# A change to a kernel

A Trainium2 kernel in Tile for eight cores. Each change is traced through the code before it is run; then its result is given, and at the end why.

## The reference

~~~python
import numpy as np
import jax
import jax.numpy as jnp
def _softmax(x, axis=-1):
    return jax.nn.softmax(x, axis=axis)
def _gelu(x):
    return jax.nn.gelu(x, approximate=True)
def _silu(x):
    return jax.nn.silu(x)
def _sigmoid(x):
    return jax.nn.sigmoid(x)
def _layernorm(x, axis=-1, eps=1e-5):
    m = jnp.mean(x, axis=axis, keepdims=True)
    v = jnp.var(x, axis=axis, keepdims=True)
    return (x - m) / jnp.sqrt(v + eps)
def _scatter_add(tgt, idx, src, axis=0):
    return tgt.at[idx].add(src)
def _segment_sum(src, seg, n):
    return jax.ops.segment_sum(src, seg, n)
kernel_name = 'mk_adj_resnorm_d1_adj_1024_4cbaf3'
def setup_float32(seed: int = 0):
    np.random.seed(seed)
    _w = jnp.asarray
    def _rec_inputs():
        import jax
        import jax.numpy as jnp
        _gk = jax.random.key(0)
        x = -0.0002928 + 1 * jax.random.normal(jax.random.fold_in(_gk, 1), (4096, 1024), jnp.float32)
        _w = (1.0 + jnp.arange(4096, dtype=jnp.float32)) ** -0.5
        _w = _w / _w.mean()
        _pij = jnp.clip(0.0078125 * _w[:, None] * _w[None, :], 0.0, 1.0)
        _a = jax.random.uniform(jax.random.fold_in(_gk, 2), (4096, 4096)) < _pij
        _af = _a.astype(jnp.float32)
        adj = _af
        return x, adj
    x, adj = _rec_inputs()
    def _L0_gnn_setup():
        import jax, jax.numpy as jnp
        import numpy as np
        N = 4096
        D_IN = 1024
        H = 16
        DH = D_IN // H
        ALPHA = 0.2
        MASK_VAL = -65500.0
        key = jax.random.key(0)
        ks = jax.random.split(key, 7)
        x = jax.random.normal(ks[0], (N, D_IN), dtype=jnp.float32)
        adj = jax.random.randint(ks[1], (N, N), 0, 2).astype(jnp.float32)
        s = 1.0 / np.sqrt(D_IN)
        W_seq = jax.random.normal(ks[2], (D_IN, D_IN), dtype=jnp.float32) * s
        a1 = jax.random.normal(ks[3], (DH,), dtype=jnp.float32) / np.sqrt(DH)
        a2 = jax.random.normal(ks[4], (DH,), dtype=jnp.float32) / np.sqrt(DH)
        W_out = jax.random.normal(ks[5], (D_IN, D_IN), dtype=jnp.float32) * s
        b_out = jax.random.normal(ks[6], (D_IN,), dtype=jnp.float32) * 0.01
        return {'x': x, 'adj': adj, 'W_seq': W_seq, 'a1': a1, 'a2': a2, 'W_out': W_out, 'b_out': b_out}
    _L0_gnn_all = _L0_gnn_setup()
    _L0_gnn_in = {k: v for k, v in _L0_gnn_all.items() if k in ('W_seq', 'a1', 'a2', 'W_out', 'b_out', )}
    del _L0_gnn_all
    return {
        "x": x,
        "adj": adj,
        "L0_gnn_W_seq": _L0_gnn_in["W_seq"],
        "L0_gnn_a1": _L0_gnn_in["a1"],
        "L0_gnn_a2": _L0_gnn_in["a2"],
        "L0_gnn_W_out": _L0_gnn_in["W_out"],
        "L0_gnn_b_out": _L0_gnn_in["b_out"],
    }
def reference_float32(x, adj, L0_gnn_W_seq, L0_gnn_a1, L0_gnn_a2, L0_gnn_W_out, L0_gnn_b_out):
    import jax
    import jax.numpy as jnp
    def _L0_gnn_ref(x, adj, W_seq, a1, a2, W_out, b_out):
        import jax, jax.numpy as jnp
        import numpy as np
        N = 4096
        D_IN = 1024
        H = 16
        DH = D_IN // H
        ALPHA = 0.2
        MASK_VAL = -65500.0
        seq = (x @ W_seq).reshape(N, H, DH)
        score1 = jnp.einsum('nhd,d->hn', seq, a1)
        score2 = jnp.einsum('nhd,d->hn', seq, a2)
        scores = score1[:, :, None] + score2[:, None, :]
        scores = jax.nn.leaky_relu(scores, negative_slope=ALPHA)
        scores = scores + (1.0 - adj)[None, :, :] * MASK_VAL
        attn = jax.nn.softmax(scores, axis=-1)
        hidden = jnp.einsum('hij,jhd->ihd', attn, seq).reshape(N, D_IN)
        hidden = hidden @ W_out + b_out
        return jax.nn.elu(hidden)
    x = _layernorm(x + _L0_gnn_ref(x, adj, L0_gnn_W_seq, L0_gnn_a1, L0_gnn_a2, L0_gnn_W_out, L0_gnn_b_out), axis=-1)
    return x
_drawn_inputs = setup_float32
def setup_float32(seed=0):
    import zlib
    import numpy as np
    out = dict(_drawn_inputs(seed))
    spreads = {}
    factors = {'L0_gnn_b_out': 6.155}
    for name, (base, spread) in spreads.items():
        noise = np.random.default_rng([zlib.crc32(name.encode()), seed]).standard_normal(out[name].shape)
        drawn = base * np.exp(spread * noise) if base else spread * noise
        out[name] = jnp.asarray(drawn.astype(out[name].dtype))
    for name, factor in factors.items():
        out[name] = (out[name] * factor).astype(out[name].dtype)
    return out
def setup_inputs():
    return {k: jnp.asarray(v).astype(jnp.bfloat16) for k, v in setup_float32(0).items()}
def reference(**inputs):
    out = reference_float32(**{k: v.astype(jnp.float32) for k, v in inputs.items()})
    return jax.tree.map(lambda v: v.astype(jnp.bfloat16), out)
~~~

## The kernel

This version passes the check below.

~~~python
from contextlib import ExitStack
from concourse import bass, mybir
from concourse import replica_groups as RG
from concourse.libnrt import PhysicalAddress, get_dma_mask_from_physical
from concourse.masks import make_identity
A = mybir.ActivationFunctionType
O = mybir.AluOpType
AX = mybir.AxisListType
BF = mybir.dt.bfloat16
F32 = mybir.dt.float32
P = 128
H = 16
DH = 64
E1 = 65
NG = 4
HG = H // NG
VW = HG * E1
GW = 4 * (VW + HG) + 2 * (VW + HG)
def input_shard_spec():
    return {"adj": (("core_a", "core_b", "hbm"), None)}
def kernel(tc, ins, outs):
    nc = tc.nc
    x, adj = ins["x"], ins["adj"]
    wseq, wout = ins["L0_gnn_W_seq"], ins["L0_gnn_W_out"]
    a1, a2, bout = ins["L0_gnn_a1"], ins["L0_gnn_a2"], ins["L0_gnn_b_out"]
    out = outs[0]
    groups = [list(range(8))]
    es = ExitStack()
    with es:
        keep = es.enter_context(tc.sbuf_pool(name="keep", bufs=1))
        ident = keep.tile([P, P], BF, name="ident")
        make_identity(nc, ident[:])
        xs = keep.tile([P, 4, 1024], BF, name="xs")
        ones = keep.tile([1, P], BF, name="ones")
        R16 = keep.tile([P, 4, H], BF, name="R16")
        s1k = keep.tile([P, 4, H], F32, name="s1k")
        Wa = keep.tile([P, NG, 8, 8], BF, name="Wa")
        hidT = keep.tile([P, 8, 512], BF, name="hidT")
        adjD = keep.tile([P, 4, 5, 512], BF, name="adjD")
        adjX = keep.tile([P, 4, 3, 512], BF, name="adjX")
        An = keep.tile([P, 4, 4, 3, P], BF, name="An")
        Vs = [keep.tile([P, 8, GW], BF, name=f"V{g}") for g in range(NG)]
        rpool = es.enter_context(tc.sbuf_pool(name="rpool", bufs=3))
        psR = es.enter_context(tc.psum_pool(name="psR", bufs=1))
        nc.vector.memset(ones[:], 1.0)
        def vviews(g):
            full = Vs[g][:]
            V = full[:, :, 0:4 * VW].rearrange("p r (t h e) -> p r t h e", t=4, e=E1)
            o = 4 * VW
            C = full[:, :, o:o + 4 * HG].rearrange("p r (t h) -> p r t h", t=4)
            o += 4 * HG
            nC = full[:, :, o:o + 2 * HG].rearrange("p r (t h) -> p r t h", t=2)
            o += 2 * HG
            Vp = full[:, :, o:o + 2 * VW].rearrange("p r (t h e) -> p r t h e", t=2, e=E1)
            return V, C, nC, Vp
        def make_R(h):
            pr = psR.tile([P, 512], F32, name="pr")
            for t in range(4):
                nc.tensor.matmul(pr[:, t * P:(t + 1) * P], R16[:, t, h:h + 1].broadcast_to([P, P]), ident[:], start=True, stop=True)
            rb = rpool.tile([P, 512], BF, name="rb")
            nc.scalar.copy(rb[:], pr[:])
            return rb
        with (
            tc.sbuf_pool(name="pre", bufs=1) as pre,
            tc.sbuf_pool(name="prem", bufs=1) as prem,
            tc.psum_pool(name="psT", bufs=3) as psT,
            tc.psum_pool(name="psS", bufs=3) as psS,
            tc.psum_pool(name="psW", bufs=1) as psW,
        ):
            stg = [pre.tile([P, 4, 5, P], BF, name=f"stg{q}") for q in range(4)]
            W = pre.tile([P, NG, 8, 256], BF, name="W")
            abd = pre.tile([P, 2, 2], BF, name="abd")
            Bf = pre.tile([P, 4, H], F32, name="Bf")
            xT = hidT
            WT = adjD[:].rearrange("p q j i -> p (q j i)")[:, 0:8192].rearrange("p (c k) -> p c k", c=8)
            wv = wseq.rearrange("(k p) c -> p k c", p=P)
            pid = nc.sync.partition_id()
            for g in (0, 1, 2):
                nc.scalar.dma_start(out=W[:, g], in_=wv[:, :, g * 256:(g + 1) * 256])
            nc.vector.memset(abd[:], 0.0)
            for w, aw in ((0, a1), (1, a2)):
                for hh in range(2):
                    nc.gpsimd.dma_start(out=abd[hh * DH:(hh + 1) * DH, hh, w:w + 1], in_=aw[:, None])
            for t in range(0, 4, 2):
                nc.sync.dma_start(out=xs[:, t:t + 2, :], in_=x[bass.ds(pid * 512 + t * P, 2 * P), :].rearrange("(t p) c -> p t c", p=P))
            nc.sync.dma_start(out=W[:, 3], in_=wv[:, :, 768:1024])
            adv = adj.rearrange("(t p) (q c) -> p t q c", p=P, q=4)
            def load_adj(q):
                st = stg[q]
                nc.sync.dma_start(out=An[:, :, q, 0:2, :].rearrange("p t j c -> p t (j c)"), in_=adv[:, :, q, 0:256])
                nc.sync.dma_start(out=st[:, :, 0:2, :].rearrange("p t j c -> p t (j c)"), in_=adv[:, :, q, 256:512])
                nc.sync.dma_start(out=An[:, :, q, 2, :], in_=adv[:, :, q, 512:640])
                nc.sync.dma_start(out=st[:, :, 2:5, :].rearrange("p t j c -> p t (j c)"), in_=adv[:, :, q, 640:1024])
            for q in range(4):
                load_adj(q)
            flip = [0]
            def pcopy(dst, src):
                flip[0] ^= 1
                if flip[0]:
                    nc.scalar.copy(dst, src)
                else:
                    nc.vector.tensor_copy(dst, src)
            psw = psW.tile([P, 8, 8, 4], F32, name="psw")
            def make_Wa(g):
                for c2 in range(2):
                    pt = psT.tile([P, 8, P], BF, name="pt")
                    for k in range(8):
                        nc.tensor.transpose(pt[:, k, :], W[:, g, k, c2 * P:(c2 + 1) * P], ident[:])
                    c = g * 2 + c2
                    pcopy(WT[:, c, :].rearrange("p (k j) -> p k j", k=8), pt[:])
                    for k in range(8):
                        nc.tensor.matmul(psw[:, k, c, :], WT[:, c, k * P:(k + 1) * P], abd[:].rearrange("p a b -> p (a b)"), start=True, stop=True)
                nc.vector.tensor_copy(Wa[:, g], psw[:, :, 2 * g:2 * g + 2, :].rearrange("p k c j -> p k (c j)"))
            Bp = pre.tile([P, 2, H], F32, name="Bp")
            mines = []
            def scores(g):
                pssc = psS.tile([P, 4, HG, 2], F32, name="ps")
                for t in range(4):
                    for k in range(8):
                        nc.tensor.matmul(pssc[:, t].rearrange("p h w -> p (h w)"), xT[:, k, t * P:(t + 1) * P], Wa[:, g, k, :], start=(k == 0), stop=(k == 7))
                s1v = pssc[:, :, :, 0]
                s2v = pssc[:, :, :, 1]
                hs = slice(g * HG, (g + 1) * HG)
                mine = prem.tile([P, GW], BF, name=f"mine{g % 2}")
                Vm = mine[:, 0:4 * VW].rearrange("p (t h e) -> p t h e", t=4, e=E1)
                o = 4 * VW
                Cm = mine[:, o:o + 4 * HG].rearrange("p (t h) -> p t h", t=4)
                o += 4 * HG
                nCm = mine[:, o:o + 2 * HG].rearrange("p (t h) -> p t h", t=2)
                o += 2 * HG
                Vp = mine[:, o:o + 2 * VW].rearrange("p (t h e) -> p t h e", t=2, e=E1)
                nc.scalar.activation(Bf[:, :, hs], s2v, A.Exp)
                nc.scalar.activation(Bp[:, :, hs], s2v[:, 0:2], A.Exp, scale=0.2)
                nc.scalar.activation(Cm, s2v, A.Exp, scale=-0.8)
                nc.scalar.copy(Vm[:, :, :, DH], Bf[:, :, hs])
                nc.scalar.copy(Vp[:, :, :, DH], Bp[:, :, hs])
                nc.gpsimd.tensor_scalar(nCm, Cm[:, 0:2, :], -1.0, None, op0=O.mult)
                nc.scalar.activation(R16[:, :, hs], s1v, A.Exp, scale=0.8)
                nc.scalar.copy(s1k[:, :, hs], s1v)
                return mine, Vm, Vp, hs
            make_Wa(0)
            for t in range(4):
                pt = psT.tile([P, 8, P], BF, name="pt")
                for k in range(8):
                    nc.tensor.transpose(pt[:, k, :], xs[:, t, k * P:(k + 1) * P], ident[:])
                pcopy(xT[:, :, t * P:(t + 1) * P], pt[:])
            def adjT(q):
                st = stg[q]
                for dst, src, n in ((adjD[:, q, 0:2], st[:, :, 0:2, :], 2), (adjD[:, q, 2:4], st[:, :, 2:4, :], 2),
                                    (adjD[:, q, 4:5], st[:, :, 4:5, :], 1), (adjX[:, q, 0:2], An[:, :, q, 0:2, :], 2),
                                    (adjX[:, q, 2:3], An[:, :, q, 2:3, :], 1)):
                    pt = psT.tile([P, 2, 4, P], BF, name="pt")
                    for jj in range(n):
                        for t in range(4):
                            nc.tensor.transpose(pt[:, jj, t, :], src[:, t, jj, :], ident[:])
                    pcopy(dst.rearrange("p a (t i) -> p a t i", t=4), pt[:, 0:n])
            rbs = {}
            incs = []
            with tc.collective(replica_groups=groups, shared_outs=[v[:] for v in Vs], sems=NG) as cc:
                for g in range(NG):
                    if g == 1:
                        for g1 in range(1, NG):
                            make_Wa(g1)
                        for q in range(2):
                            adjT(q)
                        rbs[0] = make_R(0)
                        rbs[1] = make_R(1)
                    mine, Vm, Vp, hs = scores(g)
                    for th in range(2):
                        ps = psS.tile([P, 2, HG, DH], F32, name="ps")
                        for t2 in range(2):
                            t = th * 2 + t2
                            for k in range(8):
                                nc.tensor.matmul(
                                    ps[:, t2].rearrange("p h e -> p (h e)"), xT[:, k, t * P:(t + 1) * P],
                                    W[:, g, k, :], start=(k == 0), stop=(k == 7))
                        tsl = slice(th * 2, th * 2 + 2)
                        nc.vector.tensor_tensor(
                            Vm[:, tsl, :, 0:DH], ps[:], Bf[:, tsl, hs, None].broadcast_to([P, 2, HG, DH]), op=O.mult)
                        if th == 0:
                            nc.vector.tensor_tensor(
                                Vp[:, :, :, 0:DH], ps[:], Bp[:, :, hs, None].broadcast_to([P, 2, HG, DH]), op=O.mult)
                    incs.append(cc.remote_dma_broadcast_einops(Vs[g][:], mine[:], remote_sem=cc.sems[g], repeat="R p f -> S p R f"))
                    if g == 1:
                        for q in range(2, 4):
                            adjT(q)
                for g in range(NG):
                    cc.wait_inc(cc.sems[g], incs[g], acquire=[Vs[g][:]])
        with (
            tc.sbuf_pool(name="work", bufs=4, reuse_waits="tile") as work,
            tc.sbuf_pool(name="xw", bufs=6, reuse_waits="tile") as xw,
            tc.psum_pool(name="psA", bufs=2, reuse_waits="tile") as psA,
            tc.psum_pool(name="psX", bufs=3, reuse_waits="tile") as psX,
            tc.psum_pool(name="psH", bufs=2, reuse_waits="tile") as psH,
        ):
            for h in range(H):
                g, hh = divmod(h, HG)
                V, C, nC, Vp = vviews(g)
                rb = rbs[h] if h in rbs else make_R(h)
                dg = work.tile([P, 4, P], BF, name="dg")
                nc.vector.tensor_tensor(dg[:], rb[:].rearrange("p (t i) -> p t i", t=4), ident[:, None, :].broadcast_to([P, 4, P]), op=O.mult)
                acc = psA.tile([P, 4, E1], F32, name="acc")
                state = {"n": 0}
                total = 44 * 4
                def mm(stat, mov):
                    for ib in range(4):
                        n = state["n"]
                        state["n"] += 1
                        nc.tensor.matmul(acc[:, ib, :], stat[:, ib * P:(ib + 1) * P], mov, start=(n == 0), stop=(n == total - 1))
                late = []
                for q in range(4):
                    xt = []
                    for xi, (r, t) in enumerate(((2 * q, 0), (2 * q, 1), (2 * q + 1, 0))):
                        rm = psX.tile([P, 512], F32, name="rm")
                        for ib in range(4):
                            nc.tensor.matmul(rm[:, ib * P:(ib + 1) * P], An[:, ib, q, xi, :], dg[:, ib, :], start=True, stop=True)
                        Tx = xw.tile([P, 512], BF, name="Tx")
                        nc.scalar.activation(Tx[:], rm[:], A.Relu, bias=nC[:, r, t, hh:hh + 1])
                        xt.append((Tx, r, t, xi))
                    T = work.tile([P, 5, 512], BF, name="T")
                    dj = ((2 * q + 1, 2), (2 * q + 1, 3), (2 * q, 2), (2 * q, 3), (2 * q + 1, 1))
                    slots = (3, 4, 0, 1, 2)
                    for (r, t), s in zip(dj, slots):
                        nc.vector.tensor_scalar(T[:, s, :], rb[:], C[:, r, t, hh:hh + 1], None, op0=O.max)
                        if s == 4:
                            nc.gpsimd.tensor_tensor(T[:, 3:5], T[:, 3:5], adjD[:, q, 3:5], op=O.mult)
                    nc.vector.tensor_tensor(T[:, 0:3], T[:, 0:3], adjD[:, q, 0:3], op=O.mult)
                    for Tx, r, t, xi in xt:
                        mm(adjX[:, q, xi, :], Vp[:, r, t, hh, :])
                    for r, t, s in ((2 * q, 2, 0), (2 * q, 3, 1), (2 * q + 1, 1, 2)):
                        mm(T[:, s, :], V[:, r, t, hh, :])
                    for Tx, r, t, xi in xt:
                        mm(Tx[:], V[:, r, t, hh, :])
                    for a in late:
                        mm(*a)
                    late = [(T[:, s, :], V[:, 2 * q + 1, t, hh, :]) for t, s in ((2, 3), (3, 4))]
                for a in late:
                    mm(*a)
                rec = work.tile([P, 4], F32, name="rec")
                nc.vector.reciprocal(rec[:], acc[:, :, DH])
                if h % 2 == 0:
                    hid = work.tile([P, 4, 2, DH], BF, name="hid")
                for ib in range(4):
                    nc.scalar.activation(hid[:, ib, h % 2, :], acc[:, ib, 0:DH], A.Copy, scale=rec[:, ib:ib + 1])
                if h % 2 == 1:
                    ph = psH.tile([P, 4, P], BF, name="ph")
                    for ib in range(4):
                        nc.tensor.transpose(ph[:, ib, :], hid[:, ib].rearrange("p a e -> p (a e)"), ident[:])
                    nc.scalar.copy(hidT[:, h // 2, :], ph[:].rearrange("p t i -> p (t i)"))
        with (
            tc.sbuf_pool(name="tail", bufs=2) as tail,
            tc.psum_pool(name="psO", bufs=2) as psO,
        ):
            bo = tail.tile([1, 1024], BF, name="bo")
            nc.sync.dma_start(out=bo[:], in_=bout[None, :])
            wo = Vs[0][:].rearrange("p r f -> p (r f)")[:, 0:8192].rearrange("p (k c) -> p k c", k=8)
            nc.sync.dma_start(out=wo, in_=wout.rearrange("(k p) c -> p k c", p=P))
            ob = adjX[:].rearrange("p q j i -> p (q j i)")[:, 0:4096].rearrange("p (t c) -> p t c", t=4)
            Gs = [Vs[g][:].rearrange("p r f -> p (r f)")[:, 0:8192].rearrange("p (r c) -> p r c", r=8) for g in (1, 2, 3)]
            Gs.append(adjD[:].rearrange("p q j i -> p (q j i)")[:, 0:8192].rearrange("p (r c) -> p r c", r=8))
            mh = tail.tile([P, 1], F32, name="mh")
            nc.gpsimd.memset(mh[:], -0.5)
            for ib in range(4):
                po = psO.tile([P, 2, 512], F32, name="po")
                for c in range(2):
                    nc.tensor.matmul(po[:, c, :], ones[:], bo[:, c * 512:(c + 1) * 512], start=True, stop=False)
                    for k in range(8):
                        nc.tensor.matmul(po[:, c, :], hidT[:, k, ib * P:(ib + 1) * P], wo[:, k, c * 512:(c + 1) * 512], start=False, stop=(k == 7))
                pof = po[:].rearrange("p a b -> p (a b)")
                ex = tail.tile([P, 1024], BF, name="ex")
                z = tail.tile([P, 1024], F32, name="z")
                st = tail.tile([P, 2, 6], F32, name="st")
                mv_ = tail.tile([P, 2], F32, name="mv_")
                sd = tail.tile([P, 1], F32, name="sd")
                rs = tail.tile([P, 1], F32, name="rs")
                nm = tail.tile([P, 1], F32, name="nm")
                nc.scalar.activation(ex[:], pof, A.Exp)
                nc.vector.scalar_tensor_tensor(z[:], pof, 0.0, xs[:, ib, :], op0=O.max, op1=O.add)
                nc.vector.scalar_tensor_tensor(z[:], ex[:], 1.0, z[:], op0=O.min, op1=O.add)
                for c in range(2):
                    nc.vector.bn_stats(out=st[:, c, :], in_=z[:, c * 512:(c + 1) * 512])
                nc.vector.bn_aggr(out=mv_[:], in_=st[:])
                nc.vector.tensor_scalar(sd[:], mv_[:, 1:2], 1e-5, None, op0=O.add)
                nc.gpsimd.tensor_tensor(rs[:], sd[:], mh[:], op=O.pow)
                nc.vector.scalar_tensor_tensor(nm[:], mv_[:, 0:1], -1.0, rs[:], op0=O.mult, op1=O.mult)
                nc.scalar.activation(ob[:, ib, :], z[:], A.Identity, scale=rs[:], bias=nm[:])
            ov = out.rearrange("(r t p) c -> p r t c", p=P, t=4)
            with tc.collective(replica_groups=groups, shared_outs=Gs, sems=4) as cc:
                for arm in tc.SwitchCoreId([mybir.EngineType.Pool], n=128):
                    rank = arm.logical % 8
                    base = arm.logical - rank
                    tgt = RG.logical_to_physical_core_id(base, arm.node_id_4)
                    pa = PhysicalAddress.from_phys(tgt, node_id=arm.node_id_4)
                    if rank == 0:
                        cc.wait_entry_barrier(synchronizes=Gs)
                        tot = 0
                        for r in range(1, 8):
                            src = RG.logical_to_physical_core_id(base + r, arm.node_id_4)
                            tot += get_dma_mask_from_physical(src, tgt).bit_count()
                        for ib in range(4):
                            cc.wait_inc(cc.sems[ib], tot, acquire=[Gs[ib]])
                    else:
                        mask = get_dma_mask_from_physical(arm.pa.phys, tgt)
                        for ib in range(4):
                            cc.remote_dma(Gs[ib][:, rank, :], ob[:, ib, :], remote_sem=cc.sems[ib], pid=pa.pnc, routing_id=pa.rid, dma_engine_mask=mask)
            n = 0
            for ib in range(4):
                for r in range(8):
                    src = ob[:, ib, :] if r == 0 else Gs[ib][:, r, :]
                    (nc.sync if n % 2 == 0 else nc.scalar).dma_start(out=ov[:, r, ib, :], in_=src)
                    n += 1
~~~

## The check

Each version is built for the chip and then run in the instruction-level simulator with its race detector on. The run must end, and the outputs must be finite and agree with the reference within bounds. A version can fail by a data race, a semaphore race, a deadlock, NaN or inf, wrong values, a read of memory that it has not written, or a refusal by the build. The simulator fills memory that was never written with NaN and refuses most reads of bytes that still belong to an earlier tile. Tile gives a tile its slot at its first write; tiles of one tag take their slots in the order in which the code first writes them, while other ready work may be reordered; a deadlock over slots is found when the kernel is built. The race detector takes semaphore waits and drains, with what follows from them, as order. Queue order serves between TensorE's matmuls and transposes, except in the row-tile case below; on another engine it does not order a compute instruction's write after an earlier compute instruction's read, whatever the distance. It also counts as data races, when nothing orders them, two engines on one PSUM bank and 32-partition quadrant, reads included; two matmuls from different row tiles of one tiling mode into one bank and quadrant; and two Pool instructions in which different Q7 cores both read or both write the same 16 partitions, the cores being counted from each operand's start partition. A wait on an engine's compute instruction covers its earlier compute instructions. Most reads of SBUF or PSUM bytes last written under another tensor's name are refused, padding included.

## Change 1, to the kernel above

~~~diff
--- before.py
+++ after.py
@@ -30,18 +30,35 @@
         keep = es.enter_context(tc.sbuf_pool(name="keep", bufs=1))
         ident = keep.tile([P, P], BF, name="ident")
         make_identity(nc, ident[:])
-        xs = keep.tile([P, 4, 1024], BF, name="xs")
         ones = keep.tile([1, P], BF, name="ones")
         R16 = keep.tile([P, 4, H], BF, name="R16")
         s1k = keep.tile([P, 4, H], F32, name="s1k")
+        Bf = keep.tile([P, 4, H], F32, name="Bf")
+        Bp = keep.tile([P, 2, H], F32, name="Bp")
+        abd = keep.tile([P, 2, 2], BF, name="abd")
         Wa = keep.tile([P, NG, 8, 8], BF, name="Wa")
         hidT = keep.tile([P, 8, 512], BF, name="hidT")
         adjD = keep.tile([P, 4, 5, 512], BF, name="adjD")
         adjX = keep.tile([P, 4, 3, 512], BF, name="adjX")
         An = keep.tile([P, 4, 4, 3, P], BF, name="An")
         Vs = [keep.tile([P, 8, GW], BF, name=f"V{g}") for g in range(NG)]
+        Vf = [v[:].rearrange("p r f -> p (r f)") for v in Vs]
+        W = Vf[3][:, 0:8192].rearrange("p (g k c) -> p g k c", g=NG, k=8)
+        stg = [Vf[3][:, 8192:10752]] + [Vf[2][:, i * 2560:(i + 1) * 2560] for i in range(3)]
+        stg = [v.rearrange("p (t j c) -> p t j c", t=4, j=5) for v in stg]
+        xs = Vf[2][:, 7680:11776].rearrange("p (t c) -> p t c", t=4)
         rpool = es.enter_context(tc.sbuf_pool(name="rpool", bufs=3))
-        psR = es.enter_context(tc.psum_pool(name="psR", bufs=1))
+        body = ExitStack()
+        prem = body.enter_context(tc.sbuf_pool(name="prem", bufs=1))
+        work = body.enter_context(tc.sbuf_pool(name="work", bufs=4, reuse_waits="tile"))
+        xw = body.enter_context(tc.sbuf_pool(name="xw", bufs=6, reuse_waits="tile"))
+        psA = body.enter_context(tc.psum_pool(name="psA", bufs=2, reuse_waits="tile"))
+        psX = body.enter_context(tc.psum_pool(name="psX", bufs=6, reuse_waits="tile"))
+        def bank():
+            px = psX.tile([P, 512], F32, name="px")
+            return px[:]
+        def bbank():
+            return bank().bitcast(BF).rearrange("p (k c) -> p k c", k=8)
         nc.vector.memset(ones[:], 1.0)
         def vviews(g):
             full = Vs[g][:]
@@ -54,33 +71,23 @@
             Vp = full[:, :, o:o + 2 * VW].rearrange("p r (t h e) -> p r t h e", t=2, e=E1)
             return V, C, nC, Vp
         def make_R(h):
-            pr = psR.tile([P, 512], F32, name="pr")
+            pr = bank()
             for t in range(4):
                 nc.tensor.matmul(pr[:, t * P:(t + 1) * P], R16[:, t, h:h + 1].broadcast_to([P, P]), ident[:], start=True, stop=True)
             rb = rpool.tile([P, 512], BF, name="rb")
             nc.scalar.copy(rb[:], pr[:])
             return rb
-        with (
-            tc.sbuf_pool(name="pre", bufs=1) as pre,
-            tc.sbuf_pool(name="prem", bufs=1) as prem,
-            tc.psum_pool(name="psT", bufs=3) as psT,
-            tc.psum_pool(name="psS", bufs=3) as psS,
-            tc.psum_pool(name="psW", bufs=1) as psW,
-        ):
-            stg = [pre.tile([P, 4, 5, P], BF, name=f"stg{q}") for q in range(4)]
-            W = pre.tile([P, NG, 8, 256], BF, name="W")
-            abd = pre.tile([P, 2, 2], BF, name="abd")
-            Bf = pre.tile([P, 4, H], F32, name="Bf")
+        with body:
             xT = hidT
             WT = adjD[:].rearrange("p q j i -> p (q j i)")[:, 0:8192].rearrange("p (c k) -> p c k", c=8)
             wv = wseq.rearrange("(k p) c -> p k c", p=P)
             pid = nc.sync.partition_id()
-            for g in (0, 1, 2):
-                nc.scalar.dma_start(out=W[:, g], in_=wv[:, :, g * 256:(g + 1) * 256])
             nc.vector.memset(abd[:], 0.0)
             for w, aw in ((0, a1), (1, a2)):
                 for hh in range(2):
-                    nc.gpsimd.dma_start(out=abd[hh * DH:(hh + 1) * DH, hh, w:w + 1], in_=aw[:, None])
+                    nc.scalar.dma_start(out=abd[hh * DH:(hh + 1) * DH, hh, w:w + 1], in_=aw[:, None])
+            for g in (0, 1, 2):
+                nc.scalar.dma_start(out=W[:, g], in_=wv[:, :, g * 256:(g + 1) * 256])
             for t in range(0, 4, 2):
                 nc.sync.dma_start(out=xs[:, t:t + 2, :], in_=x[bass.ds(pid * 512 + t * P, 2 * P), :].rearrange("(t p) c -> p t c", p=P))
             nc.sync.dma_start(out=W[:, 3], in_=wv[:, :, 768:1024])
@@ -100,28 +107,26 @@
                     nc.scalar.copy(dst, src)
                 else:
                     nc.vector.tensor_copy(dst, src)
-            psw = psW.tile([P, 8, 8, 4], F32, name="psw")
             def make_Wa(g):
+                psw = bank()[:, 0:64].rearrange("p (k c j) -> p k c j", k=8, c=2)
                 for c2 in range(2):
-                    pt = psT.tile([P, 8, P], BF, name="pt")
+                    pt = bbank()
                     for k in range(8):
                         nc.tensor.transpose(pt[:, k, :], W[:, g, k, c2 * P:(c2 + 1) * P], ident[:])
                     c = g * 2 + c2
-                    pcopy(WT[:, c, :].rearrange("p (k j) -> p k j", k=8), pt[:])
+                    pcopy(WT[:, c, :].rearrange("p (k j) -> p k j", k=8), pt)
                     for k in range(8):
-                        nc.tensor.matmul(psw[:, k, c, :], WT[:, c, k * P:(k + 1) * P], abd[:].rearrange("p a b -> p (a b)"), start=True, stop=True)
-                nc.vector.tensor_copy(Wa[:, g], psw[:, :, 2 * g:2 * g + 2, :].rearrange("p k c j -> p k (c j)"))
-            Bp = pre.tile([P, 2, H], F32, name="Bp")
-            mines = []
+                        nc.tensor.matmul(psw[:, k, c2, :], WT[:, c, k * P:(k + 1) * P], abd[:].rearrange("p a b -> p (a b)"), start=True, stop=True)
+                nc.vector.tensor_copy(Wa[:, g], psw.rearrange("p k c j -> p k (c j)"))
             def scores(g):
-                pssc = psS.tile([P, 4, HG, 2], F32, name="ps")
+                pssc = bank()[:, 0:32].rearrange("p (t h w) -> p t h w", t=4, w=2)
                 for t in range(4):
                     for k in range(8):
                         nc.tensor.matmul(pssc[:, t].rearrange("p h w -> p (h w)"), xT[:, k, t * P:(t + 1) * P], Wa[:, g, k, :], start=(k == 0), stop=(k == 7))
                 s1v = pssc[:, :, :, 0]
                 s2v = pssc[:, :, :, 1]
                 hs = slice(g * HG, (g + 1) * HG)
-                mine = prem.tile([P, GW], BF, name=f"mine{g % 2}")
+                mine = prem.tile([P, GW], BF, name=f"mine{g}")
                 Vm = mine[:, 0:4 * VW].rearrange("p (t h e) -> p t h e", t=4, e=E1)
                 o = 4 * VW
                 Cm = mine[:, o:o + 4 * HG].rearrange("p (t h) -> p t h", t=4)
@@ -140,60 +145,42 @@
                 return mine, Vm, Vp, hs
             make_Wa(0)
             for t in range(4):
-                pt = psT.tile([P, 8, P], BF, name="pt")
+                pt = bbank()
                 for k in range(8):
                     nc.tensor.transpose(pt[:, k, :], xs[:, t, k * P:(k + 1) * P], ident[:])
-                pcopy(xT[:, :, t * P:(t + 1) * P], pt[:])
+                pcopy(xT[:, :, t * P:(t + 1) * P], pt)
             def adjT(q):
                 st = stg[q]
                 for dst, src, n in ((adjD[:, q, 0:2], st[:, :, 0:2, :], 2), (adjD[:, q, 2:4], st[:, :, 2:4, :], 2),
                                     (adjD[:, q, 4:5], st[:, :, 4:5, :], 1), (adjX[:, q, 0:2], An[:, :, q, 0:2, :], 2),
                                     (adjX[:, q, 2:3], An[:, :, q, 2:3, :], 1)):
-                    pt = psT.tile([P, 2, 4, P], BF, name="pt")
+                    pt = bbank().rearrange("p (a t) c -> p a t c", a=2)
                     for jj in range(n):
                         for t in range(4):
                             nc.tensor.transpose(pt[:, jj, t, :], src[:, t, jj, :], ident[:])
                     pcopy(dst.rearrange("p a (t i) -> p a t i", t=4), pt[:, 0:n])
             rbs = {}
-            incs = []
-            with tc.collective(replica_groups=groups, shared_outs=[v[:] for v in Vs], sems=NG) as cc:
-                for g in range(NG):
-                    if g == 1:
-                        for g1 in range(1, NG):
-                            make_Wa(g1)
-                        for q in range(2):
-                            adjT(q)
-                        rbs[0] = make_R(0)
-                        rbs[1] = make_R(1)
-                    mine, Vm, Vp, hs = scores(g)
-                    for th in range(2):
-                        ps = psS.tile([P, 2, HG, DH], F32, name="ps")
-                        for t2 in range(2):
-                            t = th * 2 + t2
-                            for k in range(8):
-                                nc.tensor.matmul(
-                                    ps[:, t2].rearrange("p h e -> p (h e)"), xT[:, k, t * P:(t + 1) * P],
-                                    W[:, g, k, :], start=(k == 0), stop=(k == 7))
-                        tsl = slice(th * 2, th * 2 + 2)
+            def seqV(g, cc, i):
+                mine, Vm, Vp, hs = scores(g)
+                for th in range(2):
+                    ps = bank().rearrange("p (t h e) -> p t h e", t=2, e=DH)
+                    for t2 in range(2):
+                        t = th * 2 + t2
+                        for k in range(8):
+                            nc.tensor.matmul(
+                                ps[:, t2].rearrange("p h e -> p (h e)"), xT[:, k, t * P:(t + 1) * P],
+                                W[:, g, k, :], start=(k == 0), stop=(k == 7))
+                    tsl = slice(th * 2, th * 2 + 2)
+                    nc.vector.tensor_tensor(
+                        Vm[:, tsl, :, 0:DH], ps, Bf[:, tsl, hs, None].broadcast_to([P, 2, HG, DH]), op=O.mult)
+                    if th == 0:
                         nc.vector.tensor_tensor(
-                            Vm[:, tsl, :, 0:DH], ps[:], Bf[:, tsl, hs, None].broadcast_to([P, 2, HG, DH]), op=O.mult)
-                        if th == 0:
-                            nc.vector.tensor_tensor(
-                                Vp[:, :, :, 0:DH], ps[:], Bp[:, :, hs, None].broadcast_to([P, 2, HG, DH]), op=O.mult)
-                    incs.append(cc.remote_dma_broadcast_einops(Vs[g][:], mine[:], remote_sem=cc.sems[g], repeat="R p f -> S p R f"))
-                    if g == 1:
-                        for q in range(2, 4):
-                            adjT(q)
-                for g in range(NG):
-                    cc.wait_inc(cc.sems[g], incs[g], acquire=[Vs[g][:]])
-        with (
-            tc.sbuf_pool(name="work", bufs=4, reuse_waits="tile") as work,
-            tc.sbuf_pool(name="xw", bufs=6, reuse_waits="tile") as xw,
-            tc.psum_pool(name="psA", bufs=2, reuse_waits="tile") as psA,
-            tc.psum_pool(name="psX", bufs=3, reuse_waits="tile") as psX,
-            tc.psum_pool(name="psH", bufs=2, reuse_waits="tile") as psH,
-        ):
-            for h in range(H):
+                            Vp[:, :, :, 0:DH], ps, Bp[:, :, hs, None].broadcast_to([P, 2, HG, DH]), op=O.mult)
+                return mine
+            def send(cc, i, g, mine):
+                return cc.remote_dma_broadcast_einops(Vs[g][:], mine[:], remote_sem=cc.sems[i], repeat="R p f -> S p R f")
+            hids = [None]
+            def head(h):
                 g, hh = divmod(h, HG)
                 V, C, nC, Vp = vviews(g)
                 rb = rbs[h] if h in rbs else make_R(h)
@@ -211,11 +198,11 @@
                 for q in range(4):
                     xt = []
                     for xi, (r, t) in enumerate(((2 * q, 0), (2 * q, 1), (2 * q + 1, 0))):
-                        rm = psX.tile([P, 512], F32, name="rm")
+                        rm = bank()
                         for ib in range(4):
                             nc.tensor.matmul(rm[:, ib * P:(ib + 1) * P], An[:, ib, q, xi, :], dg[:, ib, :], start=True, stop=True)
                         Tx = xw.tile([P, 512], BF, name="Tx")
-                        nc.scalar.activation(Tx[:], rm[:], A.Relu, bias=nC[:, r, t, hh:hh + 1])
+                        nc.scalar.activation(Tx[:], rm, A.Relu, bias=nC[:, r, t, hh:hh + 1])
                         xt.append((Tx, r, t, xi))
                     T = work.tile([P, 5, 512], BF, name="T")
                     dj = ((2 * q + 1, 2), (2 * q + 1, 3), (2 * q, 2), (2 * q, 3), (2 * q + 1, 1))
@@ -239,14 +226,38 @@
                 rec = work.tile([P, 4], F32, name="rec")
                 nc.vector.reciprocal(rec[:], acc[:, :, DH])
                 if h % 2 == 0:
-                    hid = work.tile([P, 4, 2, DH], BF, name="hid")
+                    hids[0] = work.tile([P, 4, 2, DH], BF, name="hid")
+                hid = hids[0]
                 for ib in range(4):
                     nc.scalar.activation(hid[:, ib, h % 2, :], acc[:, ib, 0:DH], A.Copy, scale=rec[:, ib:ib + 1])
                 if h % 2 == 1:
-                    ph = psH.tile([P, 4, P], BF, name="ph")
+                    ph = bbank()
                     for ib in range(4):
                         nc.tensor.transpose(ph[:, ib, :], hid[:, ib].rearrange("p a e -> p (a e)"), ident[:])
-                    nc.scalar.copy(hidT[:, h // 2, :], ph[:].rearrange("p t i -> p (t i)"))
+                    nc.scalar.copy(hidT[:, h // 2, :], ph[:, 0:4].rearrange("p t i -> p (t i)"))
+            with tc.collective(replica_groups=groups, shared_outs=[v[:] for v in Vs[0:2]], sems=2) as cc:
+                i0 = send(cc, 0, 0, seqV(0, cc, 0))
+                for g in range(1, NG):
+                    make_Wa(g)
+                adjT(0)
+                adjT(1)
+                rbs[0] = make_R(0)
+                i1 = send(cc, 1, 1, seqV(1, cc, 1))
+                cc.wait_inc(cc.sems[0], i0, acquire=[Vs[0][:]])
+                cc.wait_inc(cc.sems[1], i1, acquire=[Vs[1][:]])
+            adjT(2)
+            adjT(3)
+            head(0)
+            m2 = seqV(2, None, 0)
+            head(1)
+            m3 = seqV(3, None, 0)
+            with tc.collective(replica_groups=groups, shared_outs=[v[:] for v in Vs[2:4]], sems=2) as cc:
+                i0 = send(cc, 0, 2, m2)
+                i1 = send(cc, 1, 3, m3)
+                cc.wait_inc(cc.sems[0], i0, acquire=[Vs[2][:]])
+                cc.wait_inc(cc.sems[1], i1, acquire=[Vs[3][:]])
+            for h in range(2, H):
+                head(h)
         with (
             tc.sbuf_pool(name="tail", bufs=2) as tail,
             tc.psum_pool(name="psO", bufs=2) as psO,
@@ -258,6 +269,8 @@
             ob = adjX[:].rearrange("p q j i -> p (q j i)")[:, 0:4096].rearrange("p (t c) -> p t c", t=4)
             Gs = [Vs[g][:].rearrange("p r f -> p (r f)")[:, 0:8192].rearrange("p (r c) -> p r c", r=8) for g in (1, 2, 3)]
             Gs.append(adjD[:].rearrange("p q j i -> p (q j i)")[:, 0:8192].rearrange("p (r c) -> p r c", r=8))
+            xs = tail.tile([P, 4, 1024], BF, name="xs")
+            nc.sync.dma_start(out=xs[:], in_=x[bass.ds(pid * 512, 512), :].rearrange("(t p) c -> p t c", p=P))
             mh = tail.tile([P, 1], F32, name="mh")
             nc.gpsimd.memset(mh[:], -0.5)
             for ib in range(4):
~~~

### Trace

**Step 1. The hunks, in the diff's order.**
- `keep` loses `xs` and gains `Bf`, `Bp` and `abd`. `W` and `stg[0]` become views of `Vs[3]`. `stg[1..3]` and `xs` become views of `Vs[2]`.
- `body` now holds `prem`, `work`, `xw`, `psA` (2) and `psX` (6). `bank()` and `bbank()` hand out tiles of the one tag `px`.
- `make_R` takes its PSUM from `bank()`. The pools `psR`, `psT`, `psS`, `psW` and `psH` are gone.
- The `abd` DMAs move from the gpsimd queue to the scalar queue.
- `make_Wa` uses a private 64-column `psw`. `scores` uses 32 columns of a bank and a tile `mine{g}` per group.
- The per-group work becomes `seqV`, the broadcast becomes `send`, and the per-head work becomes `head`, with `hids` carrying `hid`.
- The order is now: collective A on `Vs[0:2]`, `adjT(2)`, `adjT(3)`, `head(0)`, `seqV(2)`, `head(1)`, `seqV(3)`, collective B on `Vs[2:4]`, heads 2 to 15.
- The tail reloads `xs` into its own tile.

**Step 2. Bounds and overlap of the views.** `GW` = 4·264 + 2·264 = 1584, so each `V` has 8·1584 = 12672 elements per partition. In `Vs[3]`, `W` takes 0 to 8192 and `stg[0]` takes 8192 to 10752. In `Vs[2]`, three staging blocks take 0 to 7680 and `xs` takes 7680 to 11776. All are inside the row and disjoint. The DMAs write these bytes through the same tensors that are read later, so no foreign tensor name comes in.

**Step 3. SBUF space.** The small `keep` tiles come to about 1.8 KB. `hidT` is 8192, `adjD` 20480, `adjX` 12288, `An` 12288 and the four `V` 101376, giving about 156450. `rpool` adds 3072 and `prem` 4·3168 = 12672. `work` adds 4·(1024 + 5120 + 32 + 1024) = 28800 and `xw` 6144. The total is about 207140 against about 212,800, so it fits. The tail opens after `body` has closed and adds about 33 KB to 159520, which is well inside.

**Step 4. PSUM space and slot cycles.** `acc` is 4·65·4 = 1040 bytes, one bank, in two slots, and `px` has six slots, for eight banks. The tail's `psO` needs 2·2 banks after `body` closes. Can `px` deadlock? In `make_Wa` the first write goes to `pt` of c2=0, then `psw`, then `pt` of c2=1, and each `pt` is freed by its copy. In `head`, each `rm` is freed by its Relu. `seqV` holds `pssc` and at most two `ps`. No holder waits for a seventh bank, so no cycle appears.

**Step 5. Accumulation bits.** `pssc[:, t]` runs k=0..7 to the end before the next t issues `start`, so clearing the bank's bits touches only finished sums. The two `t2` groups in `ps` behave likewise. Each `psw` matmul has both start and stop. `acc` keeps a tile of its own with one `start` at n=0. The Trainium skill's PSUM page lets later disjoint columns overwrite where their bits are clear. This holds.

**Step 6. Operand shapes and engines.** `bank().bitcast(BF)` turns 512 fp32 into 1024 bf16, split into 8·128. `adjT` regroups that as a=2, t=4. The transposes write runs of 128, which are even and 4-byte aligned. `ph[:, 0:4]` covers exactly the four transposes that write it. Gpsimd touches `nCm`, the `T` slices and other SBUF tiles, never PSUM. All are legal.

**Step 7. `WT` over `adjD`.** `make_Wa(1..3)` runs before `adjT(0)`, so no live `WT` column is overwritten. `Wa` groups 1 to 3 are filled before `seqV(1)`.

**Step 8. Could peers overwrite `W`, `stg` or `xs` early?** Collective A names only `Vs[0:2]`. Collective B names `Vs[2:4]` and opens after `adjT(2)`, `adjT(3)` and `seqV(3)`, the last local readers. Its declared outputs are what readiness is signalled for, though the printed lines do not show how. `head(0)` and `head(1)` give g=0, hence `Vs[0]` only, acquired by `cc.wait_inc(cc.sems[0], i0, acquire=[Vs[0][:]])`. Heads 2 and 3 also use `Vs[0]`, 4 to 7 use `Vs[1]`, and 8 to 15 come after collective B's waits.

**Step 9. Is `xT` still the input when `seqV` reads it?** The line `xT = hidT` remains. Before the change every `scores(g)` and every `ps` matmul came ahead of head 0. Now the order must be followed by hand.
- `seqV(0)` and `seqV(1)`: `hidT` holds only the transposed x.
- `head(0)`: `h % 2 == 1` is false, so only `hid[:, ib, 0, :]` is written and `hidT` is untouched.
- `seqV(2)`: it reads `xT[:, k, ...]` for k=0..7, all intact.
- `head(1)`: `h % 2 == 1` holds, and `nc.scalar.copy(hidT[:, h // 2, :], ...)` with h // 2 = 0 writes `hidT[:, 0, 0:512]`.
- `seqV(3)`: `scores(3)` multiplies `xT[:, k, t * P:(t + 1) * P]` by `Wa[:, 3, k, :]`. At k=0 it reads `hidT[:, 0, :]`, which now holds the attention output of heads 0 and 1, not x columns 0 to 127. The `ps` matmuls against `W[:, 3, 0, :]` read the same block.

Could reordering save it? The read follows the write in the code on the same tile, so the tracked dependence makes `seqV(3)` wait for the copy. The wrong block is read on every schedule, with no race and no unwritten byte.

**Step 10. What the wrong block does.** One eighth of the contraction is replaced for heads 12 to 15, in s1, s2, `C`, `nC`, `V` and `Vp`. The true missing part has about sqrt(1/8) ≈ 35 % of the rms of `seq`. Attention weights and averaged values of a quarter of the hidden channels are therefore off by tens of per cent. The replacement is a normalised average of moderate size, so the exponentials stay finite. After `W_out`, the error adds to all 1024 columns of every row. The residual x and the other twelve heads dilute it to some hundredths of the normalised output. That is above bf16 rounding, though the exact bound is not printed.

**Step 11. Remaining places.** `hids[0]` is written in `head(0)`, kept across `seqV(2)` and completed in `head(1)`. Its `work` tag has four slots. `rbs[0]` lives in one of three `rb` slots, and `head(1)` makes its own. The tail's `xs` is loaded whole by one DMA before any `ib` reads it. `hidT[:, 0, :]` itself stays right for the output projection, since nothing rewrites it.

**Step 12. Weighing.** Space, banks, slots and collective ordering show no fault in the printed lines. The certain one is `head(1)` overwriting block 0 of `xT` before `seqV(3)` reads it. It is ordered and finite, so the comparison with the reference should be what reports it. The remaining doubt is whether the bound is loose enough to absorb the diluted error. The forecast is wrong values.

Verdict before the run: it gives wrong values (chance of passing: 7 in 100).

### Result

The version gave wrong values.

~~~text
AssertionError: relative error 5.520640e-02 > 2e-2
assert 0.05520639836959464 < 0.02
~~~

## Trying a fix

Step 9 found this fault: `head(1)` puts attention output into block 0 of `hidT`, which `seqV(3)` still reads as `xT`. The relative error 5.520640e-02 against 2e-2 is step 10's diluted error from heads 12 to 15. The last read of `xT` must precede `head(1)`.

~~~diff
--- before.py
+++ after.py
@@ -250,6 +250,6 @@
             head(0)
             m2 = seqV(2, None, 0)
+            m3 = seqV(3, None, 0)
             head(1)
-            m3 = seqV(3, None, 0)
             with tc.collective(replica_groups=groups, shared_outs=[v[:] for v in Vs[2:4]], sems=2) as cc:
                 i0 = send(cc, 0, 2, m2)
~~~

`head(0)` leaves `hidT` alone, so `seqV(2)` and `seqV(3)` both read intact x, and the copy in `head(1)` then waits for those reads. `mine2` and `mine3` have separate slots, each `px` tile is still freed by its own reader, and no SBUF or PSUM is added. `hids[0]` stays in its slot across both calls. The remaining risk is a second value fault hidden under the first; none shows in the recount. Chance of passing: 93 in 100.

The patched version passed the check.

The passing run confirms that putting `seqV(3)` ahead of `head(1)` cures the fault; it was not run on a chip. The views, both collectives and the early `head(0)` stay. Given up is the placing of `head(1)` between the last two projections. A separate 8192-byte tile for `xT` would not fit beside the 207140 of about 212,800 bytes that step 3 counts for `keep`, `rpool` and the pools of `body` together.

## Why change 1 failed

The deciding rule is that of tracked dependences: a read traced after a write of the same bytes gets the new bytes. It comes from the way Tile orders accesses, by the order in which the code writes them. Before the change every `scores(g)` call and value matmul stood ahead of head 0, which alone protected the alias `xT = hidT`. The semaphores enforce the wrong order too, so a chip would compute the same wrong sums (not run).

The trace in hindsight. The forecast was right. Step 9 decided it: it walked the new order of heads and projections by hand instead of trusting the old one. Steps 2, 3 and 4 hold on recount: `GW` 1584, 12672 elements per `V`, about 207140 bytes against about 212,800, eight PSUM banks. Step 10 left open whether the bound would absorb the diluted error; the run settles that it does not, and the size agrees with "some hundredths". Step 8 rested on unprinted lines for how readiness is signalled. The patched version keeps the same views and collectives and passed, which settles that doubt for the simulator's check only.

To carry over. When a change moves compute stages past one another, list the tiles with two names (here `xT = hidT`) and check that each read under the old name still comes before the first write, under the new one, of the bytes that it reads. Dependence tracking keeps the written order, even when that order is wrong.
